# A change to a kernel

A Trainium2 kernel in Tile for eight cores. Each change is traced through the code before it is run; then its result is given, and at the end why.

## The inputs

From the reference program:

~~~python
kernel_name = 'mk_seq_postln_d1_jaxref_r8_7f1e28'
_drawn_inputs = setup_float32
def setup_float32(seed: int=0):
    np.random.seed(seed)
    _w = jnp.asarray
    def _L0_attn_setup():
        import jax, jax.numpy as jnp
        import numpy as np
        HIDDEN = 256
        N_HEADS = 16
        HEAD_DIM = HIDDEN // N_HEADS
        def rotate_half(x):
            x1, x2 = jnp.split(x, 2, axis=-1)
            return jnp.concatenate([-x2, x1], axis=-1)
        key = jax.random.key(0)
        k0, k1, k2, k3, k4 = jax.random.split(key, 5)
        B, S = (1, 256)
        scale = 1.0 / np.sqrt(HIDDEN)
        return {'hidden_states': jax.random.normal(k0, (B, S, HIDDEN), dtype=jnp.float32), 'Wq': jax.random.normal(k1, (HIDDEN, HIDDEN), dtype=jnp.float32) * scale, 'Wk': jax.random.normal(k2, (HIDDEN, HIDDEN), dtype=jnp.float32) * scale, 'Wv': jax.random.normal(k3, (HIDDEN, HIDDEN), dtype=jnp.float32) * scale, 'Wo': jax.random.normal(k4, (HIDDEN, HIDDEN), dtype=jnp.float32) * scale, 'gate': jnp.zeros((1, N_HEADS, 1, 1), dtype=jnp.float32)}
    _L0_attn_in = _L0_attn_setup()
    def _L0_ffn_setup():
        import jax, jax.numpy as jnp
        import numpy as np
        B, S, H = (2, 128, 256)
        E, K, F = (8, 2, 176)
        N_SHARED = 2
        FS = F * N_SHARED
        ROUTED_SCALE = 1.0
        def _swiglu_mlp(x, wg, wu, wd):
            return jax.nn.silu(x @ wg.T) * (x @ wu.T) @ wd.T
        key = jax.random.key(0)
        ks = jax.random.split(key, 8)
        def w(k, shape, fan_in):
            return jax.random.normal(k, shape, jnp.float32) * (1.0 / np.sqrt(fan_in))
        return {'hidden_states': jax.random.normal(ks[0], (B, S, H), jnp.float32), 'gate_weight': w(ks[1], (E, H), H), 'w_gate': w(ks[2], (E, F, H), H), 'w_up': w(ks[3], (E, F, H), H), 'w_down': w(ks[4], (E, H, F), F), 'sw_gate': w(ks[5], (FS, H), H), 'sw_up': w(ks[6], (FS, H), H), 'sw_down': w(ks[7], (H, FS), FS)}
    _L0_ffn_in = _L0_ffn_setup()
    _d = {'L0_attn_hidden_states': _L0_attn_in['hidden_states'], 'L0_attn_Wq': _L0_attn_in['Wq'], 'L0_attn_Wk': _L0_attn_in['Wk'], 'L0_attn_Wv': _L0_attn_in['Wv'], 'L0_attn_Wo': _L0_attn_in['Wo'], 'L0_attn_gate': _L0_attn_in['gate'], 'L0_ffn_gate_weight': _L0_ffn_in['gate_weight'], 'L0_ffn_w_gate': _L0_ffn_in['w_gate'], 'L0_ffn_w_up': _L0_ffn_in['w_up'], 'L0_ffn_w_down': _L0_ffn_in['w_down'], 'L0_ffn_sw_gate': _L0_ffn_in['sw_gate'], 'L0_ffn_sw_up': _L0_ffn_in['sw_up'], 'L0_ffn_sw_down': _L0_ffn_in['sw_down']}
    _x0 = _d['L0_attn_hidden_states']
    _d['L0_attn_hidden_states'] = jax.random.normal(jax.random.fold_in(jax.random.key(0), 1), (4, 512, 256), dtype=_x0.dtype)
    del _x0
    return _d
def setup_float32(seed=0):
    import zlib
    import numpy as np
    out = dict(_drawn_inputs(seed))
    spreads = {'L0_attn_gate': (0.0, 0.742)}
    factors = {}
    for name, (base, spread) in spreads.items():
        noise = np.random.default_rng([zlib.crc32(name.encode()), seed]).standard_normal(out[name].shape)
        drawn = base * np.exp(spread * noise) if base else spread * noise
        out[name] = jnp.asarray(drawn.astype(out[name].dtype))
    for name, factor in factors.items():
        out[name] = (out[name] * factor).astype(out[name].dtype)
    return out
def setup_inputs():
    return {k: jnp.asarray(v).astype(jnp.bfloat16) for k, v in setup_float32(0).items()}
~~~

## The kernel

This version passes the check below. Parts that the changes do not touch are left out, as marked.

~~~python
import numpy as np
import ml_dtypes
from concourse import bass, mybir
from concourse.libnrt import PhysicalAddress
from concourse.replica_groups import get_dma_mask_from_physical, logical_to_physical_core_id
BF = mybir.dt.bfloat16
F32 = mybir.dt.float32
AF = mybir.ActivationFunctionType
OP = mybir.AluOpType
ET = mybir.EngineType
NH, HD, H = 16, 16, 256
E, F, FS = 8, 176, 352
NT = 14
# ... lines 14 to 18 left out
def _constants():
    inv = 1.0 / 10000.0 ** (np.arange(0, H, 2, dtype=np.float32) / np.float32(H))
# ... lines 21 to 27 left out
            sel[(128 * j + p) // F, j, p] = 1.0
    return _bf(rope), _bf(sel.reshape(16, -1))
def kernel(tc, ins, outs):
    nc = tc.nc
    x = ins["L0_attn_hidden_states"]
    out = outs[0]
    rope_np, sel_np = _constants()
    rope_d = nc.inline_tensor(rope_np, name="rope_tab")
    sel_d = nc.inline_tensor(sel_np, name="sel_tab")
    PE, ACT, DVE = ET.PE, ET.Activation, ET.DVE
    U32 = mybir.dt.uint32
    with (
        tc.sbuf_pool(name="sb", bufs=1) as sb,
        tc.sbuf_pool(name="wk", bufs=2) as wk,
        tc.psum_pool(name="ps", bufs=2) as ps,
    ):
        def big(name, shape, dt=F32):
            return ps.tile(shape, dt, name=name, tag="s", bufs=2)
        def side_bank(name, shape, dt=F32):
            return ps.tile(shape, dt, name=name, tag="c", bufs=2)
        def acc_bank(name, shape, dt=F32):
            return ps.tile(shape, dt, name=name, tag="pv", bufs=1)
        def y_bank(name, shape, dt=F32):
            return ps.tile(shape, dt, name=name, tag="y", bufs=1)
        T = {}
        for name, shape in (
# ... lines 54 to 65 stand in the diff
            T[name] = sb.tile(shape, BF, name=name)
        xT, xo, rope, ident, hmask, warm, hm = (T[k] for k in ("xT", "xo", "rope", "ident", "hmask", "warm", "hm"))
        q_r, k_r, va, kf, qf, mblk = (T[k] for k in ("q_r", "k_r", "va", "kf", "qf", "mblk"))
        woT, gwT, wdT, t1, x1, yo, x1T, cwT, recv, sel, cwp = (
            T[k] for k in ("woT", "gwT", "wdT", "t1", "x1", "yo", "x1T", "cwT", "recv", "sel", "cwp")
        )
# ... lines 72 to 78 stand in the diff
        pvs = {}
        V = {}
        qh = {}
        raws = {}
        def start():
            nc.vector.memset(warm[:].bitcast(U32), 0)
            nc.vector.memset(hm[:], 1.0)
            nc.vector.memset(ident[:], 1.0)
            nc.scalar.dma_start(out=T["nWq"][:], in_=halves(ins["L0_attn_Wq"]))
            nc.scalar.dma_start(out=T["nWk"][:], in_=halves(ins["L0_attn_Wk"]))
            nc.scalar.activation(scr[:], warm[:, 0:1], AF.Exp)
            nc.gpsimd.affine_select(
                out=ident[:], in_=ident[:], pattern=[[-1, 128]], base=0, channel_multiplier=1,
                compare_op=OP.is_equal, fill=0.0,
            )
            nc.gpsimd.affine_select(
                out=hm[:], in_=hm[:], pattern=[[-HD, 8]], base=0, channel_multiplier=1, compare_op=OP.is_ge, fill=0.0
            )
            nc.gpsimd.affine_select(
                out=hm[:], in_=hm[:], pattern=[[HD, 8]], base=HD - 1, channel_multiplier=-1, compare_op=OP.is_ge, fill=0.0
            )
            for arm in tc.SwitchCoreId([ET.SP], n=128):
                o = (arm.logical % 2) * 256
                nc.sync.dma_start_transpose(out=xT[:, :, 0:256], in_=x[0, o : o + 256, :])
                nc.sync.dma_start(out=rope[:], in_=rope_d[:, :, o : o + 512])
                nc.sync.dma_start_transpose(out=xT[:, :, 256:512], in_=x[0, 256 - o : 512 - o, :])
                nc.sync.dma_start(out=xo[:], in_=halves(x[0, o : o + 256, :]))
            nc.gpsimd.dma_start(out=T["nWv"][:], in_=halves(ins["L0_attn_Wv"]))
            nc.gpsimd.dma_start(
                out=T["gt"][:], in_=ins["L0_attn_gate"].rearrange("a h b c -> (a b c) h").to_broadcast([128, NH])
            )
            nc.gpsimd.dma_start(out=T["gwn"][:], in_=ins["L0_ffn_gate_weight"][:, :])
            nc.gpsimd.dma_start(out=T["nWo"][:], in_=halves(ins["L0_attn_Wo"]))
            nc.vector.memset(sel[:].bitcast(U32), 0)
# ... lines 113 to 119 stand in the diff
            nc.gpsimd.dma_start(out=sel[0:16, :], in_=sel_d[:, :])
            nc.gpsimd.dma_start(out=T["swdn"][:, :, 0:FS], in_=halves(ins["L0_ffn_sw_down"]))
            for hc in range(2):
                nc.sync.dma_start(
                    out=T["wdn"][:, hc],
                    in_=ins["L0_ffn_w_down"][:, hc * 128 : (hc + 1) * 128, :].rearrange("e p f -> p e f"),
                )
            nc.sync.dma_start_transpose(out=T["wTg"][:], in_=ins["L0_ffn_w_gate"].rearrange("e f h -> (e f) h"))
            nc.sync.dma_start_transpose(out=T["wTu"][:], in_=ins["L0_ffn_w_up"].rearrange("e f h -> (e f) h"))
            nc.sync.dma_start_transpose(out=T["wTsg"][:, :, 0:FS], in_=ins["L0_ffn_sw_gate"][:, :])
            nc.sync.dma_start_transpose(out=T["wTsu"][:, :, 0:FS], in_=ins["L0_ffn_sw_up"][:, :])
            for hc in range(2):
                nc.sync.dma_start_transpose(out=wdT[:, 0:11, hc * 128 : (hc + 1) * 128], in_=wd_flat[:, hc, :])
                nc.sync.dma_start_transpose(out=wdT[:, 11:14, hc * 128 : (hc + 1) * 128], in_=T["swdn"][:, hc, :])
            pwm = y_bank("pwm", [128, 256])
            for _ in range(10):
                nc.tensor.matmul(pwm[:], lhsT=warm[:, 0:128], rhs=warm[:], start=True, stop=True)
        def wtrans(k, eng, alloc):
            p = alloc("pw", [128, 2, H], BF)
            for oc in range(2):
                for hc in range(2):
                    nc.tensor.transpose(
                        p[:, hc, oc * 128 : (oc + 1) * 128], T["n" + k][:, oc, hc * 128 : (hc + 1) * 128], ident[:]
                    )
            eng(T["t" + k][:], p[:])
        def proj(wname, tok0, alloc):
            p = alloc("pq", [128, 2, 256])
            for dc in range(2):
                for hc in range(2):
                    nc.tensor.matmul(
                        p[:, dc, :], lhsT=T["t" + wname][:, hc, dc * 128 : (dc + 1) * 128],
                        rhs=xT[:, hc, tok0 : tok0 + 256], start=(hc == 0), stop=(hc == 1),
                    )
            raw = sb.tile([128, 2, 256], BF, name="raw%s%d" % (wname, tok0))
            nc.scalar.copy(raw[:], p[:])
            raws[wname, tok0] = raw
        def rot(wname, tok0, dst, dst0, dc):
            raw = raws[wname, tok0]
            a = wk.tile([128, 256], BF, name="ra")
            b = wk.tile([128, 256], BF, name="rb")
            nc.vector.tensor_tensor(out=a[:], in0=raw[:, dc, :], in1=rope[:, 0, tok0 : tok0 + 256], op=OP.mult)
            nc.vector.tensor_tensor(out=b[:], in0=raw[:, 1 - dc, :], in1=rope[:, 1, tok0 : tok0 + 256], op=OP.mult)
            nc.vector.tensor_tensor(
                out=dst[:, dc, dst0 : dst0 + 256], in0=a[:], in1=b[:], op=OP.add if dc else OP.subtract
            )
        def mask_q(qt, dc, h0=0, h1=8):
            if (qt, dc) not in qh:
                qh[qt, dc] = sb.tile([128, 8, 128], BF, name="qh%d%d" % (qt, dc))
            nc.vector.tensor_tensor(
                out=qh[qt, dc][:, h0:h1, :],
                in0=q_r[:, dc, qt * 128 : (qt + 1) * 128].unsqueeze(1).to_broadcast([128, h1 - h0, 128]),
                in1=hmask[:, h0:h1, :], op=OP.mult,
            )
        def values(t2, alloc):
            p = alloc("pv_", [128, 2, H])
            for i in range(2):
                tt = t2 * 2 + i
                for hc in range(2):
                    nc.tensor.matmul(
                        p[:, i, :], lhsT=xT[:, hc, tt * 128 : (tt + 1) * 128], rhs=T["tWv"][:, hc, :],
                        start=(hc == 0), stop=(hc == 1),
                    )
            nc.scalar.copy(va[:, t2 * 2 : t2 * 2 + 2, :, 0:HD], p[:].rearrange("p t (h d) -> p t h d", h=NH))
        sc, ex_ = {}, {}
        def scores(u):
            qt, j = divmod(u, 8)
            dc, h0 = j // 4, 2 * (j % 4)
            s = big("s", [128, 4, 2, 128])
            for kt in range(4):
                nc.tensor.matmul(
                    s[:, kt], lhsT=k_r[:, dc, kt * 128 : (kt + 1) * 128], rhs=qh[qt, dc][:, h0 : h0 + 2, :],
                    start=True, stop=True,
                )
            sc[u] = s
        def exps(u):
            e = wk.tile([128, 4, 2, 128], BF, name="e", bufs=4)
            nc.scalar.activation(e[:], sc.pop(u)[:], AF.Exp, scale=0.25)
            ex_[u] = e
        def pv_unit(u):
            qt, j = divmod(u, 8)
            e = ex_.pop(u)
            if qt not in pvs:
                pvs[qt] = (y_bank if qt else acc_bank)("pv%d" % qt, [128, NH, HD + 1])
            for hh in range(2):
# ... lines 204 to 210 stand in the diff
            for src, n in ((q_r, 256), (k_r, 512)):
                V["sq"][n] = sb.tile([128, 2, n], BF, name="sq%d" % n)
                nc.gpsimd.tensor_tensor(out=V["sq"][n][:], in0=src[:], in1=src[:], op=OP.mult)
        def check_norm():
            pn = side_bank("pn", [128, 6, 2, 8])
            for n, t0, nt in ((256, 0, 2), (512, 2, 4)):
                for t in range(nt):
                    for dc in range(2):
                        nc.tensor.matmul(
                            pn[:, t0 + t, dc, :], lhsT=V["sq"][n][:, dc, t * 128 : (t + 1) * 128], rhs=hm[:],
                            start=True, stop=True,
                        )
            V["nmax"] = sb.tile([128, 2], BF, name="nmax")
            for i, a in enumerate((pn[:, 0:2], pn[:, 2:6])):
                nc.vector.tensor_reduce(
                    V["nmax"][:, i : i + 1], a.rearrange("p t c h -> p (t c h)"), axis=mybir.AxisListType.X, op=OP.max
                )
        def check_flag():
            pf = side_bank("pf", [1, 2, 128])
            for i in range(2):
                nc.tensor.matmul(pf[:, i, :], lhsT=V["nmax"][:, i : i + 1], rhs=ident[:], start=True, stop=True)
            top = sb.tile([1, 2], F32, name="ntop")
            flag = sb.tile([1, 1], mybir.dt.int32, name="flag")
            nc.vector.tensor_reduce(top[:], pf[:], axis=mybir.AxisListType.X, op=OP.max)
            nc.vector.tensor_scalar(
                out=flag[:], in0=top[:, 0:1], scalar1=top[:, 1:2], scalar2=16.0 * LIM * LIM, op0=OP.mult, op1=OP.is_gt
            )
            V["flag"] = flag
        def exact_softmax(qt):
            if "reg" not in V:
                V["reg"] = nc.values_load(V["flag"][:], engines=(PE, ACT, DVE), min_val=0, max_val=1)
            with tc.If(V["reg"] != 0):
                mx = wk.tile([128, NH], BF, name="fmx")
                for h in range(NH):
                    s = side_bank("fs", [128, 512])
                    nc.tensor.matmul(
                        s[:], lhsT=qh[qt, h // 8][:, h % 8, :], rhs=k_r[:, h // 8, :], start=True, stop=True
                    )
                    nc.vector.tensor_reduce(mx[:, h : h + 1], s[:], axis=mybir.AxisListType.X, op=OP.max)
                pm = side_bank("fpm", [NH, 128], BF)
                nc.tensor.transpose(pm[:], mx[:], ident[:])
                neg = wk.tile([NH, 128], BF, name="fneg")
                nc.vector.memset(neg[:], -1.0)
                mb = wk.tile([NH, NH, 128], BF, name="fmb")
                nc.vector.tensor_tensor(
                    out=mb[:], in0=pm[:].unsqueeze(1).to_broadcast([NH, NH, 128]),
                    in1=ident[0:NH, 0:NH].unsqueeze(2).to_broadcast([NH, NH, 128]), op=OP.mult,
# ... lines 258 to 264 stand in the diff
                            s[:], lhsT=k_r[:, dc, kt * 128 : (kt + 1) * 128], rhs=qh[qt, dc][:, hh : hh + 4, :],
                            start=True, stop=False,
                        )
                        nc.tensor.matmul(s[:], lhsT=neg[:], rhs=mb[:, h0 : h0 + 4, :], start=False, stop=True)
                        e = wk.tile([128, 512], BF, name="fe")
                        nc.scalar.activation(e[:], s[:], AF.Exp, scale=0.25)
                        nc.tensor.matmul(
# ... lines 272 to 303 stand in the diff
                for dc in range(2):
# ... lines 305 to 311 stand in the diff
                        pm[:, dc, :], lhsT=T["kft"][:, tt, dc, :],
                        rhs=va[:, tt, dc * 8 : dc * 8 + 8, :].rearrange("p h e -> p (h e)"),
                        start=(tt == 0), stop=(tt == 3),
                    )
# ... lines 316 to 329 stand in the diff
                for hc in range(2):
                    nc.tensor.transpose(
                        p[:, hc, oc * 128 : (oc + 1) * 128], T["nWo"][:, oc, hc * 128 : (hc + 1) * 128], ident[:]
                    )
            for hc in range(2):
                nc.tensor.transpose(p[:, hc, H : H + 8], T["gwn"][:, hc * 128 : (hc + 1) * 128], ident[0:8, 0:8])
# ... lines 336 to 384 stand in the diff
            nc.vector.tensor_scalar(out=dst, in0=r, scalar1=mv[:, 0:1], scalar2=rs[:], op0=OP.subtract, op1=OP.mult)
        def attn_c(qt):
            po = (side_bank if qt else acc_bank)("po", [128, H])
            nc.tensor.matmul(po[:], lhsT=ident[:], rhs=xo[:, qt, :], start=True, stop=False)
            for dc in range(2):
                nc.tensor.matmul(po[:], lhsT=V["cT", qt][:, dc, :], rhs=woT[:, dc, :], start=False, stop=(dc == 1))
            ln_a(("l1", qt), po[:])
        def attn_d(qt):
            ln_b(("l1", qt), x1[:, qt, :])
        def router_a(qt):
            pt = side_bank("pxt", [128, 2, 128], BF)
            for hc in range(2):
                nc.tensor.transpose(pt[:, hc, :], x1[:, qt, hc * 128 : (hc + 1) * 128], ident[:])
            nc.vector.tensor_copy(x1T[:, qt], pt[:])
        def router_b(qt):
            pr = side_bank("pr", [128, 8])
            for hc in range(2):
                nc.tensor.matmul(pr[:], lhsT=x1T[:, qt, hc, :], rhs=gwT[:, hc, :], start=(hc == 0), stop=(hc == 1))
            t = {k: wk.tile([128, n], F32, name="rt_" + k) for k, n in
                 (("top", 8), ("lg", 8), ("th", 8), ("dn", 8), ("ex", 8), ("sel2", 8), ("zs", 1), ("nm", 1), ("den", 1))}
            nc.vector.tensor_copy(t["lg"][:], pr[:])
            nc.vector.max(out=t["top"][:], in_=t["lg"][:])
            nc.vector.tensor_scalar(out=t["nm"][:], in0=t["top"][:, 0:1], scalar1=-0.5, scalar2=None, op0=OP.mult)
            V["rt", qt] = t
        def router_exp(qt):
            t = V["rt", qt]
            nc.scalar.activation(t["th"][:], t["lg"][:], AF.Tanh, bias=t["nm"][:], scale=0.5)
        def router_w(qt):
            t = V["rt", qt]
            nc.vector.tensor_scalar(out=t["dn"][:], in0=t["th"][:], scalar1=-1.0, scalar2=1.0, op0=OP.mult, op1=OP.add)
            nc.vector.reciprocal(t["dn"][:], t["dn"][:])
            nc.vector.scalar_tensor_tensor(
                out=t["ex"][:], in0=t["th"][:], scalar=1.0, in1=t["dn"][:], op0=OP.add, op1=OP.mult,
                accum_out=t["zs"][:],
            )
            nc.vector.scalar_tensor_tensor(
                out=t["sel2"][:], in0=t["lg"][:], scalar=t["top"][:, 1:2], in1=t["ex"][:], op0=OP.is_ge, op1=OP.mult,
                accum_out=t["den"][:],
            )
            den = t["den"]
            nc.vector.scalar_tensor_tensor(out=den[:], in0=t["zs"][:], scalar=1e-20, in1=den[:], op0=OP.mult, op1=OP.add)
            nc.vector.reciprocal(den[:], den[:])
            nc.vector.tensor_scalar(out=cwp[:, qt, 0:8], in0=t["sel2"][:], scalar1=den[:], scalar2=None, op0=OP.mult)
        def router_t(qt):
            pc = side_bank("pcw", [128, 128], BF)
            nc.tensor.transpose(pc[:], cwp[:, qt, :], ident[:])
            nc.vector.tensor_copy(cwT[:, qt], pc[:])
        m = {}
        def units(u0):
            return min(4, NT - u0)
        def gate_up(qt, u0, part=None):
            n = units(u0)
            if ("p", qt, u0) not in m:
                m["p", qt, u0] = big("pgu", [128, 2, 4, 128])
            p = m["p", qt, u0]
            for ki, k in enumerate(("g", "u")):
                if part is not None and ki != part:
                    continue
                for i in range(n):
                    j = u0 + i
                    for hc in range(2):
                        lw = (
                            T["wT" + k][:, hc, j * 128 : (j + 1) * 128] if j < 11
                            else T["wTs" + k][:, hc, (j - 11) * 128 : (j - 10) * 128]
                        )
                        nc.tensor.matmul(p[:, ki, i, :], lhsT=lw, rhs=x1T[:, qt, hc, :], start=(hc == 0), stop=(hc == 1))
        def act_unit(qt, u0):
            n, p = units(u0), m["p", qt, u0]
            a = wk.tile([128, 4, 128], BF, name="ma", bufs=3)
            nc.scalar.activation(a[:, 0:n], p[:, 0, 0:n], AF.Silu)
            u = wk.tile([128, 4, 128], BF, name="mu", bufs=3)
            nc.scalar.copy(u[:, 0:n], p[:, 1, 0:n])
            m["au", qt, u0] = (a, u)
        def glu(qt, u0):
            n, (a, u) = units(u0), m["au", qt, u0]
            b = wk.tile([128, 4, 128], BF, name="mb", bufs=4)
            nc.vector.tensor_tensor(out=b[:, 0:n], in0=a[:, 0:n], in1=u[:, 0:n], op=OP.mult)
            m["b", qt, u0] = b
        def weight_b(qt, u0):
            pb = acc_bank("pb", [128, 4, 128])
            for i in range(min(4, 11 - u0)):
                nc.tensor.matmul(
                    pb[:, i, :], lhsT=sel[:, (u0 + i) * 128 : (u0 + i + 1) * 128], rhs=cwT[:, qt], start=True, stop=True
                )
            m["pb", qt, u0] = pb
        def weigh(qt, u0):
            n = min(4, 11 - u0)
            hT = wk.tile([128, 4, 128], BF, name="mh", bufs=3)
            nc.vector.tensor_tensor(
                out=hT[:, 0:n], in0=m["b", qt, u0][:, 0:n], in1=m["pb", qt, u0][:, 0:n], op=OP.mult
            )
            m["h", qt, u0] = hT
        def down(qt, u0, last=False):
            if ("py", qt) not in V:
                V["py", qt] = (side_bank if qt else y_bank)("py", [128, H])[:]
            py = V["py", qt]
            if u0 == 0:
                nc.tensor.matmul(py, lhsT=ident[:], rhs=x1[:, qt, :], start=True, stop=False)
            for i in range(units(u0)):
                j = u0 + i
                src = m["h" if j < 11 else "b", qt, u0]
                nc.tensor.matmul(py, lhsT=src[:, i, :], rhs=wdT[:, j, :], start=False, stop=(last and i == units(u0) - 1))
        with tc.manual_schedule(engines={ACT}):
            with tc.manual_schedule(engines={PE, DVE}):
                start()
                wtrans("Wq", nc.scalar.copy, big)
                wtrans("Wk", nc.vector.tensor_copy, big)
                proj("Wq", 0, side_bank)
                proj("Wk", 0, side_bank)
                wtrans("Wv", nc.scalar.copy, acc_bank)
                proj("Wk", 256, big)
                rot("Wq", 0, q_r, 0, 0)
                mask_q(0, 0, 0, 4)
                rot("Wk", 0, k_r, 0, 0)
                rot("Wk", 256, k_r, 256, 0)
                values(0, side_bank)
# ... lines 501 to 532 stand in the diff
                        scores(g + 1)
                    if g and g != 8:
                        pv_unit(g - 1)
                    if g in side:
# ... lines 537 to 602 stand in the diff
                    if qt == 1:
                        ln_a(("l2", 1), V["py", 1])
                        ln_b(("l2", 1), yo[:, 1, :])
                    nc.scalar.dma_start(out=outr[qt, :, 0, :], in_=yo[:, qt, :])
                    for arm in tc.SwitchCoreId([ET.Pool, ET.SP], n=256):
                        node = arm.pa.node_id
                        rank = arm.logical % 8
                        first = arm.logical - rank
                        phys = [logical_to_physical_core_id(first + r, node, trn_type="TRN2") for r in range(8)]
                        if rank:
                            pa = PhysicalAddress.from_phys(phys[0])
                            cc.remote_dma(
                                recv[:, qt, rank, :], yo[:, qt, :], remote_sem=cc.sems[qt], pid=pa.pnc, routing_id=pa.rid,
                                dma_engine_mask=get_dma_mask_from_physical(phys[rank], phys[0]),
                            )
                        else:
                            if qt == 0:
                                cc.wait_entry_barrier(synchronizes=[recv[:]])
                            n = sum(get_dma_mask_from_physical(p, phys[0]).bit_count() for p in phys[1:])
                            cc.wait_inc(cc.sems[qt], n, acquire=[recv[:, qt]])
                            nc.sync.dma_start(out=outr[qt, :, 1:8, :], in_=recv[:, qt, 1:8, :])
~~~

## The check

Each version is built for the chip and then run in the instruction-level simulator with its race detector on. The run must end, and the outputs must be finite and agree with the reference within bounds. A version can fail by a data race, a semaphore race, a deadlock, NaN or inf, wrong values, a read of memory that it has not written, or a refusal by the build. The simulator fills memory that was never written with NaN and refuses most reads of bytes that still belong to an earlier tile. Tile gives a tile its slot at its first write; tiles of one tag take their slots in the order in which the code first writes them, while other ready work may be reordered; a deadlock over slots is found when the kernel is built. The race detector takes semaphore waits and drains, with what follows from them, as order. Queue order serves between TensorE's matmuls and transposes, except in the row-tile case below; on another engine it does not order a compute instruction's write after an earlier compute instruction's read, whatever the distance. It also counts as data races, when nothing orders them, two engines on one PSUM bank and 32-partition quadrant, reads included; two matmuls from different row tiles of one tiling mode into one bank and quadrant; and two Pool instructions in which different Q7 cores both read or both write the same 16 partitions, the cores being counted from each operand's start partition. A wait on an engine's compute instruction covers its earlier compute instructions. Most reads of SBUF or PSUM bytes last written under another tensor's name are refused, padding included.

## Change 1, to the kernel above

~~~diff
--- before.py
+++ after.py
@@ -54,12 +54,12 @@
             ("xT", [128, 2, 512]), ("xo", [128, 2, H]), ("rope", [128, 2, 512]), ("ident", [128, 128]),
             ("hmask", [128, 8, 128]), ("warm", [128, 256]), ("hm", [128, 8]), ("gt", [128, NH]), ("gwn", [8, H]),
             ("sel", [128, 11 * 128]), ("swdn", [128, 2, 384]), ("wdn", [128, 2, E, F]),
-            ("va", [128, 4, NH, HD + 1]), ("cwp", [128, 2, 128]),
+            ("va", [128, 4, NH, HD + 2]), ("cwp", [128, 2, 128]),
             ("wTg", [128, 2, E * F]), ("wTu", [128, 2, E * F]), ("wTsg", [128, 2, 384]), ("wTsu", [128, 2, 384]),
             ("nWq", [128, 2, H]), ("nWk", [128, 2, H]), ("nWv", [128, 2, H]), ("nWo", [128, 2, H]),
             ("tWq", [128, 2, H]), ("tWk", [128, 2, H]), ("tWv", [128, 2, H]),
             ("q_r", [128, 2, 256]), ("k_r", [128, 2, 512]), ("kf", [128, 2, 512]), ("qf", [128, 2, 256]),
-            ("mblk", [128, 2, 136]), ("woT", [128, 2, H]), ("gwT", [128, 2, 8]), ("wdT", [128, NT, H]),
+            ("mblk", [128, 2, 144]), ("woT", [128, 2, H]), ("gwT", [128, 2, 8]), ("wdT", [128, NT, H]),
             ("kft", [128, 4, 2, 128]), ("t1", [128, 2, NH, HD]), ("x1", [128, 2, H]), ("yo", [128, 2, H]),
             ("x1T", [128, 2, 2, 128]), ("cwT", [128, 2, 128]), ("recv", [128, 2, 8, H]),
         ):
@@ -72,7 +72,7 @@
         scr = sb.tile([128, 1], F32, name="scr")
         cst = sb.tile([128, 8], F32, name="cst")
         gg = sb.tile([128, 2, NH], F32, name="gg")
-        ggr = sb.tile([128, 2, NH], F32, name="ggr")
+        ggr = sb.tile([128, NH], F32, name="ggr")
         def halves(a):
             return a.rearrange("(q p) c -> p q c", p=128)
         wd_flat = T["wdn"][:].rearrange("p c e f -> p c (e f)")
@@ -113,7 +113,7 @@
             nc.vector.memset(T["swdn"][:, :, FS:], 0.0)
             for k in ("wTsg", "wTsu"):
                 nc.vector.memset(T[k][:, :, FS:], 0.0)
-            nc.vector.memset(va[:, :, :, HD : HD + 1], 1.0)
+            nc.vector.memset(va[:, :, :, HD + 1 : HD + 2], 1.0)
             nc.vector.memset(cst[:], -0.5)
             nc.vector.memset(cwp[:], 0.0)
             nc.vector.tensor_copy(hmask[:], hm[:].unsqueeze(2).to_broadcast([128, 8, 128]))
@@ -204,7 +204,7 @@
                 h = 2 * j + hh
                 for kt in range(4):
                     nc.tensor.matmul(
-                        pvs[qt][:, h, :], lhsT=e[:, kt, hh, :], rhs=va[:, kt, h, :], start=(kt == 0), stop=(kt == 3)
+                        pvs[qt][:, h, :], lhsT=e[:, kt, hh, :], rhs=va[:, kt, h, 0 : HD + 1], start=(kt == 0), stop=(kt == 3)
                     )
         def check_sq():
             V["sq"] = {}
@@ -258,7 +258,7 @@
                 )
                 for h0 in range(0, NH, 4):
                     dc, hh = h0 // 8, h0 % 8
-                    po = acc_bank("fpo", [4 * (HD + 1), 512])
+                    po = acc_bank("fpo", [4 * (HD + 2), 512])
                     for kt in range(4):
                         s = side_bank("fs", [128, 512])
                         nc.tensor.matmul(
@@ -272,32 +272,29 @@
                             po[:], lhsT=va[:, kt, h0 : h0 + 4, :].rearrange("p h e -> p (h e)"), rhs=e[:],
                             start=(kt == 0), stop=(kt == 3),
                         )
-                    oT = wk.tile([4 * (HD + 1), 4, 128], BF, name="foT")
+                    oT = wk.tile([4 * (HD + 2), 4, 128], BF, name="foT")
                     nc.vector.tensor_copy(oT[:].rearrange("p h t -> p (h t)"), po[:])
-                    pt = side_bank("fpt", [128, 4, 85], BF)
+                    pt = side_bank("fpt", [128, 4, 90], BF)
                     ptf = pt[:].rearrange("p h e -> p (h e)")
                     for h in range(4):
-                        nc.tensor.transpose(ptf[:, h * 68 : (h + 1) * 68], oT[:, h, :], ident[0:68, 0:68])
+                        nc.tensor.transpose(ptf[:, h * 72 : (h + 1) * 72], oT[:, h, :], ident[0:72, 0:72])
                     ra = wk.tile([128, 4], F32, name="fra")
                     nc.vector.reciprocal(ra[:], pt[:, :, HD])
-                    nc.vector.tensor_tensor(out=ra[:], in0=ra[:], in1=ggr[:, 1, h0 : h0 + 4], op=OP.mult)
                     nc.vector.tensor_tensor(
                         out=V["t2", qt][:, h0 : h0 + 4, :], in0=pt[:, :, 0:HD],
                         in1=ra[:].unsqueeze(2).to_broadcast([128, 4, HD]), op=OP.mult,
                     )
         fx = {}
-        def feats_exp():
-            for src, n in ((k_r, 512), (q_r, 256)):
-                fx[n] = sb.tile([128, 2, n], BF, name="fx%d" % n)
-                nc.scalar.activation(fx[n][:], src[:], AF.Exp)
+        def feats_exp(n):
+            fx[n] = sb.tile([128, 2, n], BF, name="fx%d" % n)
+            nc.scalar.activation(fx[n][:], (k_r if n == 512 else q_r)[:], AF.Exp)
         def feats_relu():
             for src, n in ((k_r, 512), (q_r, 256)):
                 fx["r", n] = sb.tile([128, 2, n], BF, name="rl%d" % n)
                 nc.vector.tensor_scalar(out=fx["r", n][:], in0=src[:], scalar1=0.0, scalar2=None, op0=OP.max)
-        def feats():
-            for dst, n in ((kf, 512), (qf, 256)):
-                nc.vector.tensor_scalar(out=fx[n][:], in0=fx[n][:], scalar1=1.0, scalar2=None, op0=OP.min)
-                nc.vector.tensor_tensor(out=dst[:], in0=fx[n][:], in1=fx["r", n][:], op=OP.add)
+        def feats(n):
+            nc.vector.tensor_scalar(out=fx[n][:], in0=fx[n][:], scalar1=1.0, scalar2=None, op0=OP.min)
+            nc.vector.tensor_tensor(out=(kf if n == 512 else qf)[:], in0=fx[n][:], in1=fx["r", n][:], op=OP.add)
         def memory_t(t0):
             pt = side_bank("pkf", [128, 2, 2, 128], BF)
             for i in range(2):
@@ -305,7 +302,7 @@
                     nc.tensor.transpose(pt[:, i, dc, :], kf[:, dc, (t0 + i) * 128 : (t0 + i + 1) * 128], ident[:])
             nc.vector.tensor_copy(T["kft"][:, t0 : t0 + 2], pt[:])
         def memory():
-            pm = side_bank("pm", [128, 2, 136])
+            pm = side_bank("pm", [128, 2, 144])
             for dc in range(2):
                 for tt in range(4):
                     nc.tensor.matmul(
@@ -316,14 +313,18 @@
             nc.vector.tensor_tensor(
                 out=mblk[:].rearrange("p c (h e) -> p c h e", h=8),
                 in0=pm[:].rearrange("p c (h e) -> p c h e", h=8),
-                in1=hmask[:, :, 0 : HD + 1].unsqueeze(1).to_broadcast([128, 2, 8, HD + 1]), op=OP.mult,
+                in1=hmask[:, :, 0 : HD + 2].unsqueeze(1).to_broadcast([128, 2, 8, HD + 2]), op=OP.mult,
             )
         def gates_exp():
             nc.scalar.activation(gg[:, 0, :], T["gt"][:], AF.Exp, scale=-1.0)
             nc.scalar.activation(gg[:, 1, :], T["gt"][:], AF.Exp, scale=1.0)
         def gates():
-            nc.vector.tensor_scalar(out=gg[:], in0=gg[:], scalar1=1.0, scalar2=None, op0=OP.add)
-            nc.vector.reciprocal(ggr[:], gg[:])
+            nc.vector.tensor_scalar(
+                out=va[:, :, :, HD], in0=gg[:, 1, :].unsqueeze(1).to_broadcast([128, 4, NH]), scalar1=1.0, scalar2=None,
+                op0=OP.add,
+            )
+            nc.vector.tensor_scalar(out=gg[:, 0, :], in0=gg[:, 0, :], scalar1=1.0, scalar2=None, op0=OP.add)
+            nc.vector.reciprocal(ggr[:], gg[:, 0, :])
         def prep_wo():
             p = side_bank("pwo", [128, 2, H + 8], BF)
             for oc in range(2):
@@ -336,49 +337,52 @@
             nc.vector.tensor_copy(woT[:], p[:, :, 0:H])
             nc.vector.tensor_copy(gwT[:], p[:, :, H : H + 8])
         def lin(qt):
-            pm = side_bank("pmo", [128, NH, HD + 1])
+            pm = side_bank("pmo", [128, NH, HD + 2])
             for dc in range(2):
                 nc.tensor.matmul(
                     pm[:, dc * 8 : dc * 8 + 8, :].rearrange("p h e -> p (h e)"),
                     lhsT=qf[:, dc, qt * 128 : (qt + 1) * 128], rhs=mblk[:, dc, :], start=True, stop=True,
                 )
             ra = wk.tile([128, NH], F32, name="ra0")
-            nc.vector.reciprocal(ra[:], pm[:, :, HD])
-            nc.vector.tensor_tensor(out=ra[:], in0=ra[:], in1=ggr[:, 0, :], op=OP.mult)
+            nc.vector.reciprocal(ra[:], pm[:, :, HD + 1])
+            nc.vector.tensor_tensor(out=ra[:], in0=ra[:], in1=ggr[:], op=OP.mult)
             nc.vector.tensor_tensor(
                 out=t1[:, qt], in0=pm[:, :, 0:HD], in1=ra[:].unsqueeze(2).to_broadcast([128, NH, HD]), op=OP.mult
             )
-        def attn_a(qt):
+        def attn_a(qt, h0=0, h1=NH):
             pv = pvs[qt]
-            ra = wk.tile([128, NH], F32, name="ra1")
-            nc.vector.reciprocal(ra[:], pv[:, :, HD])
-            nc.vector.tensor_tensor(out=ra[:], in0=ra[:], in1=ggr[:, 1, :], op=OP.mult)
-            t2 = wk.tile([128, NH, HD], BF, name="t2")
+            if ("t2", qt) not in V:
+                V["t2", qt] = wk.tile([128, NH, HD], BF, name="t2")
+            ra = wk.tile([128, NH], F32, name="ra1", bufs=3)
+            nc.vector.reciprocal(ra[:, h0:h1], pv[:, h0:h1, HD])
             nc.vector.tensor_tensor(
-                out=t2[:], in0=pv[:, :, 0:HD], in1=ra[:].unsqueeze(2).to_broadcast([128, NH, HD]), op=OP.mult
-            )
-            V["t2", qt] = t2
+                out=V["t2", qt][:, h0:h1, :], in0=pv[:, h0:h1, 0:HD],
+                in1=ra[:, h0:h1].unsqueeze(2).to_broadcast([128, h1 - h0, HD]), op=OP.mult,
+            )
         def attn_s(qt):
-            t2 = V["t2", qt]
-            cb = wk.tile([128, NH, HD], BF, name="cb")
-            nc.vector.tensor_tensor(out=cb[:], in0=t1[:, qt], in1=t2[:], op=OP.add)
-            V["cb", qt] = cb[:].rearrange("p h e -> p (h e)")
+            V["pct", qt] = side_bank("pct", [128, 2, 128])
+            for dc in range(2):
+                nc.tensor.matmul(
+                    V["pct", qt][:, dc, :], lhsT=t1[:, qt, dc * 8 : dc * 8 + 8, :], rhs=ident[:], start=True, stop=False
+                )
         def attn_b(qt):
-            pt = side_bank("pct", [128, 2, 128], BF)
+            cT = wk.tile([128, 2, 128], BF, name="cT")
             for dc in range(2):
-                nc.tensor.transpose(pt[:, dc, :], V["cb", qt][:, dc * 128 : (dc + 1) * 128], ident[:])
-            cT = wk.tile([128, 2, 128], BF, name="cT")
-            nc.vector.tensor_copy(cT[:], pt[:])
+                nc.tensor.matmul(
+                    V["pct", qt][:, dc, :], lhsT=V["t2", qt][:, dc * 8 : dc * 8 + 8, :], rhs=ident[:],
+                    start=False, stop=True,
+                )
+            nc.vector.tensor_copy(cT[:], V["pct", qt][:])
             V["cT", qt] = cT
         def ln_a(key, r):
             st = wk.tile([128, 6], F32, name="st")
             mv = wk.tile([128, 2], F32, name="mv")
             nc.vector.bn_stats(st[:], r)
             nc.vector.bn_aggr(mv[:], st[:])
-            ve = wk.tile([128, 1], F32, name="ve")
             rs = wk.tile([128, 1], F32, name="rs")
-            nc.vector.tensor_scalar(out=ve[:], in0=mv[:, 1:2], scalar1=1e-5, scalar2=None, op0=OP.add)
-            nc.gpsimd.tensor_tensor(out=rs[:], in0=ve[:], in1=cst[:, 0:1], op=OP.pow)
+            nc.vector.scalar_tensor_tensor(
+                out=rs[:], in0=mv[:, 1:2], scalar=1e-5, in1=cst[:, 0:1], op0=OP.add, op1=OP.pow
+            )
             V[key] = (r, mv, rs)
         def ln_b(key, dst):
             r, mv, rs = V[key]
@@ -501,32 +505,31 @@
                 values(1, side_bank)
                 scores(0)
                 gates_exp()
+                gates()
                 mask_q(0, 0, 4, 8)
                 rot("Wq", 0, q_r, 0, 1)
                 rot("Wk", 0, k_r, 0, 1)
                 rot("Wk", 256, k_r, 256, 1)
                 mask_q(0, 1)
                 side = {
-                    1: lambda: (prep_wo(), check_sq()),
-                    2: feats_relu,
-                    3: feats,
-                    4: lambda: (memory_t(0), gates()),
-                    5: lambda: (memory_t(2), mask_q(1, 0)),
-                    6: lambda: (memory(), check_norm()),
-                    7: lambda: (check_flag(), lin(0)),
-                    8: lambda: (attn_a(0), mask_q(1, 1), exact_softmax(0), attn_s(0)),
-                    9: lambda: lin(1),
-                    10: lambda: attn_b(0),
-                    11: lambda: attn_c(0),
-                    12: lambda: attn_d(0),
-                    13: lambda: router_a(0),
-                    14: lambda: (router_b(0), gate_up(0, 0, 0)),
-                    15: lambda: gate_up(0, 0, 1),
+                    1: lambda: (prep_wo(), check_sq(), feats_exp(512), feats_relu()),
+                    2: lambda: feats(512),
+                    3: lambda: (check_norm(), memory_t(0), feats_exp(256)),
+                    4: lambda: (check_flag(), memory_t(2), feats(256)),
+                    5: lambda: (memory(), mask_q(1, 0)),
+                    6: lambda: lin(0),
+                    7: lambda: lin(1),
+                    8: lambda: (attn_a(0), attn_s(0), exact_softmax(0)),
+                    9: lambda: (attn_b(0), mask_q(1, 1)),
+                    10: lambda: attn_c(0),
+                    11: lambda: attn_d(0),
+                    12: lambda: router_a(0),
+                    13: lambda: router_b(0),
+                    14: lambda: (router_exp(0), router_w(0), gate_up(0, 0, 0)),
+                    15: lambda: (attn_a(1, 0, 14), router_t(0), attn_s(1)),
                 }
                 for g in range(16):
                     exps(g)
-                    if g == 2:
-                        feats_exp()
                     if g == 8:
                         pv_unit(7)
                     if g + 1 < 16:
@@ -537,66 +540,64 @@
                         side[g]()
                     if g == 8:
                         nc.vector.tensor_copy(recv[0:1, 0, 0, 0:1], mblk[0:1, 0, 0:1])
-                router_exp(0)
                 pv_unit(15)
-                attn_a(1)
+                attn_a(1, 14, 16)
                 exact_softmax(1)
-                attn_s(1)
-                gate_up(0, 4)
+                gate_up(0, 0, 1)
+                attn_b(1)
                 act_unit(0, 0)
-                attn_b(1)
-                router_w(0)
+                gate_up(0, 4, 0)
+                attn_c(1)
+                gate_up(0, 4, 1)
                 act_unit(0, 4)
-                attn_c(1)
-                router_t(0)
+                glu(0, 0)
+                weight_b(0, 0)
+                weigh(0, 0)
                 gate_up(0, 8)
-                weight_b(0, 0)
-                glu(0, 0)
+                attn_d(1)
                 act_unit(0, 8)
-                weigh(0, 0)
-                attn_d(1)
                 glu(0, 4)
-                down(0, 0)
                 weight_b(0, 4)
+                router_a(1)
                 weigh(0, 4)
+                router_b(1)
+                router_exp(1)
                 gate_up(0, 12)
                 act_unit(0, 12)
-                router_a(1)
+                down(0, 0)
+                router_w(1)
                 glu(0, 8)
                 weight_b(0, 8)
-                down(0, 4)
-                router_b(1)
-                router_exp(1)
                 weigh(0, 8)
                 gate_up(1, 0)
-                router_w(1)
+                act_unit(1, 0)
+                down(0, 4)
+                router_t(1)
                 glu(0, 12)
-                act_unit(1, 0)
                 down(0, 12)
                 down(0, 8, True)
-                router_t(1)
                 gate_up(1, 4)
+                act_unit(1, 4)
+                glu(1, 0)
                 weight_b(1, 0)
-                glu(1, 0)
                 weigh(1, 0)
-                act_unit(1, 4)
                 ln_a(("l2", 0), V["py", 0])
                 gate_up(1, 8)
+                act_unit(1, 8)
                 glu(1, 4)
                 weight_b(1, 4)
+                weigh(1, 4)
                 down(1, 0)
-                weigh(1, 4)
+                gate_up(1, 12)
+                act_unit(1, 12)
                 ln_b(("l2", 0), yo[:, 0, :])
-                act_unit(1, 8)
-                gate_up(1, 12)
                 glu(1, 8)
                 weight_b(1, 8)
                 weigh(1, 8)
-                act_unit(1, 12)
                 down(1, 4)
                 glu(1, 12)
-                down(1, 8)
-                down(1, 12, True)
+                down(1, 12)
+                down(1, 8, True)
             outr = out[:, :, :].flatten_outer_dims().rearrange("(r q p) c -> q p r c", r=8, q=2)
             with tc.collective(replica_groups=[list(range(8))], shared_outs=[recv[:]], sems=2) as cc:
                 for qt in range(2):
~~~

### Trace

1. Hunks in order.
 - `va` rows grow to 18 columns and `mblk` to 144.
 - `ggr` shrinks to `[128, NH]`.
 - The ones column of `va` moves to 17.
 - `pv_unit` reads columns 0:17.
 - The fallback uses 72 rows and pitch 90, and drops its gate multiply.
 - `feats_exp` and `feats` are split by size.
 - `pm` and the mask widen to 144 and 18.
 - `gates` writes `va[..., HD]`.
 - `lin` normalises by column 17.
 - `attn_a` takes head ranges.
 - `attn_s` and `attn_b` form the sum and transpose in PSUM tile `pct` (tag "c").
 - `ln_a` moves pow to the vector engine.
 - The `side` table and the tail are reordered over tags "s", "c", "pv", "y" and "ma", "mu", "mb", "mh".

2. Is every column of `va` written before use? `values` writes 0:16, the memset writes 17, and `gates()` writes column 16 as 1+exp(g) for shape [128,4,16]. `gates()` follows `gates_exp()` and precedes the loop, so `pv_unit(0)` at g=1 comes later. All three writes are to the same tile, and Tile tracks the dependencies. Closed.

3. Is the gate algebra kept? PV column 16 is now sum(e)·(1+exp(g)), and its reciprocal contains the old `ggr[:,1]`. `lin` uses column 17, the plain sum, times 1/(1+exp(-g)). Both match, apart from a bf16 rounding of 1+exp(g).

4. Shapes. 8·18 = 144 fits `mblk`, `pm` and the slices of `pmo`. `pmo` is 16·18·4 = 1152 bytes, within one 2 KiB bank. In the fallback, head h's diagonal block lies at 72h+18h = 90h, which is the pitch of `pt`. The last read is 3·90+16 = 286, below the 288 written. The 72-row output is legal. Closed.

5. Pow on the vector engine: `scalar_tensor_tensor` with add 1e-5, then pow with `cst` = -0.5. Both tensor inputs are SBUF tiles starting at partition 0, so the different-quadrant hazard does not arise. That pow was used before on GpSimd; the Trainium skill does not say whether VectorE has it, and no printed line denies it.

6. `attn_a(1, 0, 14)` at g=15 follows `pv_unit(14)`, which is j=6 and writes heads 12 and 13. Heads 0 to 13 are therefore complete. `pv_unit(15)` then writes heads 14 and 15 in the same bank; its start clears bits, not data, and Tile serialises the two engines on the bank. `attn_a(1, 14, 16)` fills the rest of `t2` before `attn_b(1)`. Closed.

7. `attn_s`, by hand for qt=0. `pct` is `[128, 2, 128]` F32, 1024 bytes per partition, so dc=0 (bytes 0–511) and dc=1 (512–1023) share one bank. Both outputs cover all 128 partitions. The matmuls run:
 - dc=0, lhsT=`t1` heads 0–7, `start=True, stop=False`: bits of columns 0–127 set, data = t1 transposed.
 - dc=1, lhsT=`t1` heads 8–15, `start=True, stop=False`: what happens to the bits of columns 0–127?
 The Trainium skill's PSUM page says that a `first_mm` matmul clears the written bits over the entire 2 KiB bank on the quadrants written, whichever bytes it writes. Columns 0–127 keep their data but lose their bits; only columns 128–255 end set.

8. `attn_b(0)` at g=9 then issues `start=False, stop=True` for dc=0 from `t2`. The bits of columns 0–127 are clear, so the matmul overwrites. The result there is t2 alone, and t1 for heads 0–7 is gone. For dc=1, columns 128–255 still have their bits, so t1+t2 is right. Does the dc=0 matmul itself clear anything? It has no start, so no. The same page names this case of two groups open in one bank and quadrant and says that no error is raised.

9. Could other code restore it? Between the two calls `exact_softmax(0)` uses other tiles, and two live PSUM tiles never share a bank. `cT` is copied from `pct` right after, then multiplied by `woT` in `attn_c`. The same sequence occurs for qt=1 (`attn_s(1)` at g=15, `attn_b(1)` after the loop). So on every schedule the gated linear-memory term of heads 0–7 is missing from the attention result of both query tiles. In `proj`, `values`, `memory` and `scores` each group is finished before the next start in its bank, so they do not meet this.

10. Size of the error: `t1` is a gated average of values over 512 tokens, so it is smaller than the residual `xo`. Rough figures are 0.04 times a gate near 0.5, over half the heads, against a residual of about 1. That gives an error of one to two hundredths after `woT`, above bf16 rounding, and it also shifts router logits, so some top-2 choices can change. The bound of the check is not printed, which leaves some doubt.

11. Tag "c" around `exact_softmax`: `pct` holds one of two slots across the If. Inside, `fs`, `fpm`, `fs`, `fpt` live one after another in program order: each `fs` is read by the reduce or the exp before the next use needs its slot. One free slot suffices with allocation from a free pool. The later `po`, `pxt`, `pr`, `pcw` and `py` follow releases written earlier: `attn_b(1)` precedes `attn_c(1)`.

12. Tag "s": `pgu(0,0)` at g=14 takes the slot freed by `exps(14)`; `pgu(0,4)` follows `exps(15)`; `pgu(0,8)` follows `act_unit(0,0)`; `pgu(1,0)` follows `act_unit(0,8)`; the last, (1,12), follows `act_unit(1,4)`. Tag "pv": each `pb` follows the previous `weigh`. Tag "y": `py` for qt=0 follows `attn_a(1, 14, 16)`. No cycle.

13. SBUF tags: "ma"/"mu" with 3 slots: the fourth, `act_unit(0,12)`, follows `glu(0,0)`; the last, (1,12), follows `glu(1,0)`. "mb" with 4: `glu(1,0)` follows `weigh(0,0)`. "mh" with 3: `weigh(1,0)` follows `down(0,0)`. `down(q,12)` before `down(q,8,True)` keeps a single start and the stop last. Closed.

14. Reordered side work: `feats(512)` at g=2 precedes `memory_t(0)` at 3; `feats(256)` at 4 precedes `lin(0)` at 6; `mask_q(1,1)` at 9 precedes `scores(12)`, issued at g=11; `router_b(0)` at 13 precedes `router_exp(0)` at 14. Closed.

15. Weighing. The only fault that the printed lines establish is the second start in `attn_s`, certain on every schedule, and by the PSUM page silent on the chip: finite values lacking the linear term for heads 0–7. No race, cycle or unwritten read was found. The forecast is wrong values, with the residual doubt being the unseen tolerance.

Verdict before the run: it gives wrong values (chance of passing: 17 in 100).

### Result

The version deadlocked.

~~~text
concourse.bass_interp.DeadlockException: Deadlock detected!
Tile fs_1039 (needed by I-1037, BassTileConditionalBlock from kernel.py::242) is waiting for a slot of tag 'c' of pool 'ps' (bufs=2); only 1 of that tag's slots is held (by pct_1022), but this control-flow block can't start until as many are free as its body uses.
If the tiles on a line above must be live at the same time, raise bufs= for their tag or give some of them another tag.
Core 0, ins I-1233, InstTensorCopy from kernel.py::542 deadlocked waiting for instruction I-1037, BassTileConditionalBlock from kernel.py::242 to start in instruction I-1233
Core 0, ins I-1235, InstActivation from kernel.py::196 deadlocked waiting for instruction I-1037, BassTileConditionalBlock from kernel.py::242 to start in instruction I-1235
Core 0, ins I-1237, InstMatmult from kernel.py::189 deadlocked waiting for instruction I-1037, BassTileConditionalBlock from kernel.py::242 to start in instruction I-1237
Core 0, ins I-1238, InstMatmult from kernel.py::189 deadlocked waiting for instruction I-1237, InstMatmult from kernel.py::189 to start in instruction I-1238
Core 0, ins I-1239, InstMatmult from kernel.py::189 deadlocked waiting for instruction I-1238, InstMatmult from kernel.py::189 to start in instruction I-1239
Core 0, ins I-1242, InstMatmult from kernel.py::206 deadlocked waiting for instruct
~~~

## Trying a fix

The message says that `fs_1039`, needed by conditional I-1037, wants tag "c" of pool "ps" (bufs=2), `pct_1022` holds one slot, and the block starts only when as many are free as its body uses. Its body rotates `fs`, `fpm` and `fpt` through both. The change wrote `pct` in `attn_s(0)` before `exact_softmax(0)`; its release needs `attn_b(0)` at g=9, behind the block. I-1233, I-1235, I-1237 merely wait; the text is cut at "for instruct". `attn_s(1)` before `exact_softmax(1)` repeats it. With its tag and `bufs` kept, and the tags of the block's own tiles too, `pct` must be first written after each conditional. Steps 7 and 8 also hold: the second start erases the first open group's bits. Running both matmuls per `dc` inside `attn_b` supplies both; moving `attn_s` alone would leave the overwrite.

~~~diff
--- before.py
+++ after.py
@@ -360,13 +360,11 @@
                 in1=ra[:, h0:h1].unsqueeze(2).to_broadcast([128, h1 - h0, HD]), op=OP.mult,
             )
-        def attn_s(qt):
+        def attn_b(qt):
             V["pct", qt] = side_bank("pct", [128, 2, 128])
+            cT = wk.tile([128, 2, 128], BF, name="cT")
             for dc in range(2):
                 nc.tensor.matmul(
                     V["pct", qt][:, dc, :], lhsT=t1[:, qt, dc * 8 : dc * 8 + 8, :], rhs=ident[:], start=True, stop=False
                 )
-        def attn_b(qt):
-            cT = wk.tile([128, 2, 128], BF, name="cT")
-            for dc in range(2):
                 nc.tensor.matmul(
                     V["pct", qt][:, dc, :], lhsT=V["t2", qt][:, dc * 8 : dc * 8 + 8, :], rhs=ident[:],
@@ -520,5 +518,5 @@
                     6: lambda: lin(0),
                     7: lambda: lin(1),
-                    8: lambda: (attn_a(0), attn_s(0), exact_softmax(0)),
+                    8: lambda: (attn_a(0), exact_softmax(0)),
                     9: lambda: (attn_b(0), mask_q(1, 1)),
                     10: lambda: attn_c(0),
@@ -527,5 +525,5 @@
                     13: lambda: router_b(0),
                     14: lambda: (router_exp(0), router_w(0), gate_up(0, 0, 0)),
-                    15: lambda: (attn_a(1, 0, 14), router_t(0), attn_s(1)),
+                    15: lambda: (attn_a(1, 0, 14), router_t(0)),
                 }
                 for g in range(16):
~~~

Both "c" slots can drain before each conditional, since no `pct` is written until `attn_b`, and `cT` releases it at once. Each `dc` group now closes before the next start clears the bank's bits, so all sixteen heads keep `t1`. No tile or byte is added. The order of tags "s", "pv" and "y" shows no cycle. Remaining risk: vector pow, the rounded gate column and left-out lines, none of which has yet run to values. Chance of passing: 88 in 100.

The patched version stopped with an error in the simulator.

~~~text
concourse.bass_interp.WorkerFailure: Worker process crashed during simulation: 1 (exit code 1), 2 (exit code 1), 3 (exit code 1), 4 (exit code 1), 5 (exit code 1), 6 (exit code 1), 7 (exit code 1), 8 (exit code 1)
Worker 1 raised NotImplementedError: DVE TensorScalarPtr wait:S[DVE_88]>=95 out=[dt.float32@rs_1279_set:[[1, 128], [1, 1]]] in=[dt.float32@mv_1276_set+1:[[2, 128], [1, 1]], 0.00001, dt.float32@cst_144_set:[[8, 128], [1, 1]]] op0=AluOpType.add reverse0=False op1=AluOpType.pow reverse1=False apply_transpose=False is_tensor_scalar_addr=False is_scalar_tensor_tensor=True is_tensor_tensor_scan=False negate_second_output=False  update:S[DVE_88]++1 layer=timed_kernel: pow has no VectorE implementation on trn2 (neuron-cc rejects it); use GpSimd
(The other workers' errors are in this exception's `raised`, and on stderr.)
~~~

### A second try, on top of the first

The run shows the first fault gone: the build no longer reports the slot deadlock, and another fault that it hid now shows. Whether the values are right is still unseen. Worker 1 stops at the DVE instruction with `op0=AluOpType.add`, `op1=AluOpType.pow`, inputs `mv_1276` and `cst_144` and output `rs_1279`: pow has no VectorE implementation on trn2, and the message names GpSimd. That is the `scalar_tensor_tensor` which the change put into `ln_a`, called for both query tiles of `l1` and of `l2`. The repair must supply the power -0.5 of variance plus 1e-5; here that is done on an engine that has pow. The earlier pair does so: `ve` by a vector add, then `nc.gpsimd.tensor_tensor` with pow, both in SBUF. No other printed line uses pow, so only this line goes back.

~~~diff
--- before.py
+++ after.py
@@ -379,7 +379,7 @@
             nc.vector.bn_aggr(mv[:], st[:])
             rs = wk.tile([128, 1], F32, name="rs")
-            nc.vector.scalar_tensor_tensor(
-                out=rs[:], in0=mv[:, 1:2], scalar=1e-5, in1=cst[:, 0:1], op0=OP.add, op1=OP.pow
-            )
+            ve = wk.tile([128, 1], F32, name="ve")
+            nc.vector.tensor_scalar(out=ve[:], in0=mv[:, 1:2], scalar1=1e-5, scalar2=None, op0=OP.add)
+            nc.gpsimd.tensor_tensor(out=rs[:], in0=ve[:], in1=cst[:, 0:1], op=OP.pow)
             V[key] = (r, mv, rs)
         def ln_b(key, dst):
~~~

The two instructions are those of the passing version, and Tile adds the waits between the vector engine and GpSimd. `ve` adds 4 data bytes per partition in each of two slots, padded, where `ggr` and other tiles changed little. No cycle arises, as each `ve` is read by its own pow. The risk left is a wrong value or race behind this stop: the bf16 gate column and the transposing matmuls have not yet been compared. Chance of passing: 89 in 100.

The patched version passed the check.

The run confirms that the slot deadlock and the refused pow are gone and that the outputs agree with the reference; the patched version was not run on a chip. The patch cures both. It gives up the early `t1` matmuls of `attn_s` and the change's vector pow; the rest of the change stays. No run tested the move at `attn_s(1)`, or the closing of each `dc` group, alone.

## Why change 1 failed

The deciding rule comes from the message: a conditional starts only when the slots that its body uses for tiles first written there are free at entry. Tile schedules everything inside an If as one discrete unit. Before the change `pct` was allocated in `attn_b`, after each block, so it was never live across one.

The run showed a second fault, and its message gives the rule: VectorE has no pow on trn2, and neuron-cc rejects it. `ln_a` was safe while pow ran on GpSimd.

On a chip. The build stops while the instructions are being ordered, so no program exists and nothing reaches a chip.

The trace in hindsight. Step 11 went wrong. It saw that "`pct` holds one of two slots across the If" and closed with "One free slot suffices with allocation from a free pool". That assumed that slots are handed out one by one inside the block, without checking how an If is scheduled. The If is a discrete unit, its body writes several "c" tiles while `bufs=2`, and `attn_b(0)`, which frees `pct`, is written after it. Putting those lines together raised the question, though the exact entry rule appears only in the message.

Step 5 checked the start partitions of the inputs but left open whether VectorE has pow. Absence of a denial was taken as enough, and the first try ran into it. The verdict then rested on one fault alone.

Steps 7 to 9 follow the PSUM page's rule for written bits, but no run tested what they forecast: the build stopped first, and both tries already carried the closed groups. Step 10's error sizes stay guesses.

To carry over. When a change makes a tile, in PSUM or in SBUF, live across a `tc.If`, compare the slots of its tag left free at entry with the number the block's body uses for tiles first written there, and check whether the tile's last reader is written after the block. When it moves an operation to another engine, settle first that the engine has it.
